# A change to a kernel

A Trainium2 kernel in Tile for eight cores. Each change is traced through the code before it is run; then its result is given, and at the end why.

## The inputs

From the reference program:

~~~python
kernel_name = 'mk_adj_resnorm_d2_adj_r2_e45fdf'
~~~

The reference program's inputs, by name, type and shape, before any split over the cores:

~~~text
x: bfloat16 [64, 128, 128]
adj: bfloat16 [64, 128, 128]
L0_gnn_widths: bfloat16 [20]
L0_gnn_offsets: bfloat16 [20]
L0_gnn_w_in2f: bfloat16 [128, 128]
L0_gnn_fw1: bfloat16 [20, 128]
L0_gnn_fb1: bfloat16 [128]
L0_gnn_fw2: bfloat16 [128, 128]
L0_gnn_fb2: bfloat16 [128]
L0_gnn_ow1: bfloat16 [128, 128]
L0_gnn_ob1: bfloat16 [128]
L0_gnn_ow2: bfloat16 [128, 128]
L0_gnn_ob2: bfloat16 [128]
L1_gnn_W: bfloat16 [128, 128]
L1_gnn_b: bfloat16 [128]
~~~

## The kernel

This version passes the check below. Parts that the changes do not touch are left out, as marked.

~~~python
import math
import concourse.bass as bass
import concourse.tile as tile
from concourse import mybir
from concourse.replica_groups import PhysicalAddress, get_dma_mask_from_physical, logical_to_physical_core_id
F32 = mybir.dt.float32
BF16 = mybir.dt.bfloat16
I16 = mybir.dt.int16
I32 = mybir.dt.int32
ACT = mybir.ActivationFunctionType
ALU = mybir.AluOpType
P = 128
B = 8
NS = 7
NO = 16
R = 20
LOG2 = math.log(2.0)
SQ = math.sqrt(math.pi) / 2
EPS = 1e-5
MAGIC = 1.5 * 2.0**23
CORES = [list(range(8))]
NC_ = 4
PE, AC, DV, PO = "pe", "act", "dve", "pool"
SLOTS = {"a": 1, "h": 2, "w": 2, "t": 4, "q": 1, "S": 3, "Z": 3}
HOP = {PE: 196, AC: 174, DV: 160, PO: 80}
class Plan:
    def __init__(self):
        self.ops, self.writers, self.tiles, self.rows, self.held = [], {}, {}, {}, {}
    def op(self, eng, cost, reads, writes, fn, tile=None, at=0, bias=0, row=None):
# ... lines 30 to 33 left out
        deps = [w for r in reads for w in self.writers.get(r, ())]
        deps += [w for r in writes for w in self.writers.get(r, ())]
        self.ops.append(dict(eng=eng, cost=cost, deps=sorted(set(deps)), fn=fn, at=at, tile=tile, bias=bias, prev=prev, keys=list(reads) + list(writes)))
# ... lines 37 to 40 left out
    def order(self):
        ops = self.ops
# ... lines 43 to 99 left out
def kernel(tc, ins, outs):
# ... lines 101 to 104 left out
    with tc.sbuf_pool(name="const", bufs=1) as cp, \
         tc.sbuf_pool(name="work", bufs=1) as wp, \
         tc.psum_pool(name="psum", bufs=1) as pp:
        def sb(name, shape, dt=BF16):
            return cp.tile(shape, dt, name=name)
# ... lines 110 to 112 left out
        prm = sb("prm", [R, P + 2])
        sp.dma_start(out=A[:, 0:4, :], in_=adj[:, 0:4, :])
        act.dma_start(out=A[:, 4:8, :], in_=adj[:, 4:8, :])
        sp.dma_start(out=prm[:, 0:P], in_=ins["L0_gnn_fw1"])
        sp.dma_start(out=prm[:, P:P + 1], in_=ins["L0_gnn_widths"].unsqueeze(1))
        sp.dma_start(out=prm[:, P + 1:P + 2], in_=ins["L0_gnn_offsets"].unsqueeze(1))
# ... lines 119 to 127 left out
        sp.dma_start(out=fb1[:], in_=ins["L0_gnn_fb1"].unsqueeze(1))
        sp.dma_start(out=fw2[:], in_=ins["L0_gnn_fw2"])
        sp.dma_start(out=rows[:, 0, :], in_=ins["L0_gnn_fb2"].unsqueeze(0))
        sp.dma_start(out=ow1[:], in_=ins["L0_gnn_ow1"])
        sp.dma_start(out=ob1[:], in_=ins["L0_gnn_ob1"].unsqueeze(1))
        sp.dma_start(out=ow2[:], in_=ins["L0_gnn_ow2"])
        sp.dma_start(out=rows[:, 1, :], in_=ins["L0_gnn_ob2"].unsqueeze(0))
        sp.dma_start(out=Wn[:], in_=ins["L1_gnn_W"])
        sp.dma_start(out=rows[:, 2, :], in_=ins["L1_gnn_b"].unsqueeze(0))
        ones = sb("ones", [P, P])
        avg = sb("avg", [P, P])
        ident = sb("ident", [P, P])
        halfpi = sb("halfpi", [P, 1], F32)
        zc = sb("zc", [P, 1], F32)
        epsc = sb("epsc", [P, 1], F32)
        mhalf = sb("mhalf", [P, 2], F32)
        nl = sb("nl", [P, 2, P])
# ... lines 145 to 151 stand in the diff
        KHI = K32[:].bitcast(BF16).rearrange("p (n t) -> p n t", t=2)
        c128 = sb("c128", [P, B, NS], I16)
        iotaS = sb("iotaS", [P, P, NS])
        tri = sb("tri", [P, P])
# ... lines 156 to 160 left out
        scl = sb("scl", [120, 1], F32)
        nbias = sb("nbias", [120, 1], F32)
        fw1_bd = sb("fw1_bd", [120, 6, P])
        AT = sb("AT", [P, B, P])
        ATf = AT[:].rearrange("p b i -> p (b i)")
# ... lines 166 to 169 left out
        dx = sb("dx", [P, 10, R, 6])
        sn = sb("sn", [P, 56], F32)
        YR = sb("YR", [P, B, 2, P])
        XT = sb("XT", [P, B, P])
        FT = sb("FT", [120, 10, P])
        fb1f = sb("fb1f", [P, 1], F32)
# ... lines 176 to 179 left out
        S0 = sb("S0", [P, 1])
        FB = sb("FB", [P, B, P])
        neg = sb("neg", [P, B, P])
        negc = sb("negc", [P, 1], F32)
# ... lines 184 to 194 stand in the diff
        OH = sb("OH", [P, B, P, NS])
        CW = sb("CW", [P, P])
        YC = sb("YC", [P, B, P])
        M = sb("M", [P, B, P])
# ... lines 199 to 209 left out
        ovc = sb("ovc", [P, 5], F32)
        ovb = sb("ovb", [P, 4])
        jrow = sb("jrow", [P, P], I16)
        OHJ = sb("OHJ", [P, B, P])
        ZO = sb("ZO", [P, P])
# ... lines 215 to 226 stand in the diff
        brow = sb("brow", [P, 2, P])
        rn = sb("rn", [P, B], F32)
        crow = sb("crow", [P, P])
        orow = sb("orow", [P, P])
        N = 2 * P
        EV = [sb(f"EV{c}", [P, 8, N]) for c in range(NC_)]
        AG = sb("AG", [P, NC_, N])
        ZW = sb("ZW", [P, P])
        ZT = sb("ZT", [P, P])
        T = {}
        pl = Plan()
        half = [pp.tile([P, 512], F32, name=f"half{k}") for k in range(2)]
        def ps(key, tag, shape=None, dt=F32):
# ... lines 240 to 245 left out
            T[key] = pp.tile(list(shape), dt, name=key.replace(".", "_"), tag=tag, bufs=SLOTS[tag])
            return T[key]
        def work(key, tag, shape, dt=BF16, bufs=4):
            T[key] = wp.tile(list(shape), dt, name=key.replace(".", "_"), tag=tag, bufs=SLOTS.get(tag, bufs))
# ... lines 250 to 252 left out
        def add(eng, cost, reads, writes, tile=None, at=0, bias=0, row=None):
            def deco(fn):
                pl.op(eng, cost, reads, writes, fn, tile, at, bias, row)
                return fn
            return deco
        def warm(t, n):
            for k in range(n):
                pe.matmul(t[:], lhsT=ones[:], rhs=ones[:].unsqueeze(1).to_broadcast([P, 4, P]), start=True, stop=True)
        for key, cost, fn in (
            ("ones", 141, lambda: dve.memset(ones[:], 1.0)),
            ("sel0", 385, lambda: dve.memset(sel6[:], 0.0)),
# ... lines 264 to 270 stand in the diff
            ("d80", 39, lambda: dve.memset(d8[:], 0.0)),
            ("FB", 335, lambda: dve.memset(FB[:], 0.0)),
            ("dr0", 39, lambda: dve.memset(dr[:], 0.0)),
        ):
            pl.op(DV, cost, [], [key], fn, bias=1e6 if key == "ones" else 0 if key in ("FB", "dr0") else 20000)
        for key, cost, fn in (
            ("ident", 238, lambda: pool.affine_select(out=ident[:], in_=ones[:], pattern=[[-1, P]], compare_op=ALU.is_equal,
# ... lines 278 to 286 left out
            ("tri", 238, lambda: pool.affine_select(out=tri[:], in_=ones[:], pattern=[[1, P]], compare_op=ALU.is_gt,
# ... lines 288 to 290 left out
            ("fb1f", 124, lambda: pool.tensor_copy(out=fb1f[:], in_=fb1[:])),
# ... lines 292 to 294 left out
        ):
            b = {"ident": 1e6, "K16": 9e5, "c128": 8e5, "iotaS": 7e5}.get(key, 0)
            pl.op(PO, cost, ["ones"], [key], fn, at={"fb1f": 6500, "ob1f": 9000}.get(key, 450), bias=b)
        @add(AC, 1283, [], ["sinld"], bias=1e6)
        def _():
            act.preload_act_table(ACT.Sin)
            act.dma_start(out=X[:], in_=ins["x"].rearrange("b i c -> i b c"))
        @add(DV, 131, ["ident"], ["selR"], bias=30000)
        def _():
            dve.tensor_copy(out=selR[:], in_=ident[0:R, 0:R].unsqueeze(2).to_broadcast([R, R, 6]))
        @add(DV, 131, ["ident", "sel0"], ["sel6"], bias=30000)
        def _():
            dve.tensor_copy(
                out=sel6[:].rearrange("p (a b) -> p a b", b=121)[:, :, 0:120].rearrange("p a (r u) -> p a r u", u=6)[:, :, :, 0],
                in_=ident[0:R, 0:R].unsqueeze(1).to_broadcast([R, 6, R]))
        ps("psw", "q")
        for h in range(2):
            @add(PE, 428 if h else 428 + 5 * 427, ["ident"] + (["psT"] if h else []), ["psT", f"psT{h}"], at=3600 if h else 650,
                 tile=("w", "psT") if h == 0 else None, bias=1e6)
            def _(h=h):
                if h == 0:
                    ps("psT", "w", (P, B, P), BF16)
                    warm(T["psw"], 5)
                for b in range(4 * h, 4 * h + 4):
                    pe.transpose(T["psT"][:, b, :], A[:, b, :], ident[:])
            @add(AC, 478, [f"psT{h}", "psT"], [f"AT{h}"], bias=1e6)
            def _(h=h):
                act.copy(out=AT[:, 4 * h:4 * h + 4, :], in_=T["psT"][:, 4 * h:4 * h + 4, :])
        for k in range(2):
            @add(PE, 330, ["sel6"], [f"psBD{k}"], at=4000, tile=("h", f"psBD{k}"))
            def _(k=k):
                t = ps(f"psBD{k}", "h")
                for u in range(3 * k, 3 * k + 3):
                    pe.matmul(t[0:120, (u % 3) * P:(u % 3 + 1) * P], lhsT=sel6[:, u * 120:(u + 1) * 120],
                              rhs=prm[:, 0:P], start=True, stop=True)
            @add(DV, 465, [f"psBD{k}"], [f"fw1{k}"])
            def _(k=k):
                dve.tensor_copy(out=fw1_bd[:, 3 * k:3 * k + 3, :].rearrange("p u g -> p (u g)"), in_=T[f"psBD{k}"][0:120, 0:3 * P])
        @add(PE, 350, ["AT0", "AT1", "selR", "ident"], ["psM"], at=5500, tile=("t", "psM"))
        def _():
            t = ps("psM", "t")
# ... lines 336 to 357 stand in the diff
                sl = slice(512 * h, 512 * h + 512)
                dve.scalar_tensor_tensor(out=KHI[:, sl, 1], in0=ATf[:, sl], scalar=5.0, in1=ATf[:, sl],
                                         op0=ALU.is_lt, op1=ALU.mult)
            @add(DV, 808, [f"K32{h}"], [f"K8{h}"])
            def _(h=h):
                for b in range(4 * h, 4 * h + 4):
                    dve.max(out=K8[:, b, :], in_=K32[:, b * P:(b + 1) * P])
        @add(DV, 98, ["K80", "K81", "d80"], ["d8"])
        def _():
            dve.tensor_scalar(out=d8[:, 0:56].rearrange("p (b s) -> p b s", s=NS), in0=K8h[:, :, 0:NS, 1], scalar1=0.0,
                              scalar2=None, op0=ALU.max)
        @add(DV, 381, ["d8"], ["dx"])
        def _():
            dve.tensor_copy(out=dx[:], in_=d8[:].rearrange("p (g u) -> p g u", u=6).unsqueeze(2).to_broadcast([P, 10, R, 6]))
        @add(AC, 1040, ["AT0", "AT1", "sinld", "halfpi"], ["SR"])
        def _():
            act.activation(YR[:, :, 1, :], AT[:], ACT.Sin, bias=halfpi[:], scale=-math.pi / 10)
        @add(AC, 233 + 1283, ["d8", "SR"], ["sn", "derf"], bias=1000)
        def _():
            act.activation(sn[:], d8[:, 0:56], ACT.Sin, bias=halfpi[:], scale=-math.pi / 10)
            act.preload_act_table(ACT.Derivative_Erf)
        for g, (g0, g1) in enumerate(((0, 4), (4, 8), (8, 10))):
            @add(PE, mm(128 * (g1 - g0)) + (427 * 3 if g == 0 else 0), ["dx", "ident"], [f"psD{g}"], tile=("h", f"psD{g}"))
            def _(g=g, g0=g0, g1=g1):
                t = ps(f"psD{g}", "h")
                if g == 0:
                    warm(t, 1)
                for q in range(g0, g1):
                    pe.matmul(t[0:120, (q - g0) * P:(q - g0 + 1) * P], lhsT=dx[:, q, :, :].rearrange("p r u -> p (r u)"),
                              rhs=ident[:], start=True, stop=True)
            @add(AC, 365 if g == 2 else 700, [f"psD{g}", "scl", "derf"], [f"FT{g}"] + ([] if g < 2 else []))
            def _(g=g, g0=g0, g1=g1):
                act.activation(FT[:, g0:g1, :].rearrange("p g n -> p (g n)"), T[f"psD{g}"][0:120, 0:(g1 - g0) * P],
                               ACT.Derivative_Erf, bias=nbias[:], scale=scl[:])
        @add(AC, 1283, ["FT0", "FT1", "FT2"], ["spld"])
        def _():
            act.preload_act_table(ACT.Softplus)
        @add(PE, 860, ["ident"], ["psX"], at=5500, tile=("w", "psX"))
        def _():
            t = ps("psX", "w", (P, B, P), BF16)
            for b in range(B):
                pe.transpose(t[:, b, :], X[:, b, :], ident[:])
        @add(AC, 904, ["psX"], ["XT"])
        def _():
            act.copy(out=XT[:], in_=T["psX"][:])
        for h in range(2):
            @add(PE, 428, ["XT"], [f"psY{h}"], at=6000, tile=("aw"[h], f"psY{h}"))
            def _(h=h):
                t = ps(f"psY{h}", "aw"[h])
                for b in range(4):
                    pe.matmul(t[:, b * P:(b + 1) * P], lhsT=XT[:, 4 * h + b, :], rhs=w_in[:], start=True, stop=True)
            @add(DV, 602, [f"psY{h}"], [f"Y{h}"])
            def _(h=h):
                dve.tensor_copy(out=YR[:, 4 * h:4 * h + 4, 0, :], in_=T[f"psY{h}"][:].rearrange("p (b f) -> p b f", f=P))
        @add(DV, 185, ["K80", "K81", "c128"], ["idx2"])
        def _():
            dve.tensor_tensor(out=idx2[:], in0=K8l[:, :, 0:NS, 0].unsqueeze(2).to_broadcast([P, B, 2, NS]),
                              in1=c128[:].unsqueeze(2).to_broadcast([P, B, 2, NS]), op=ALU.subtract)
# ... lines 416 to 424 left out
            def _(b=b):
                pool.tensor_tensor(out=YW[:, b, :, :], in0=YR[:, b, 0:1, :].to_broadcast([P, NS, P]),
                                   in1=w2[:, b, 0, :].unsqueeze(2).to_broadcast([P, NS, P]), op=ALU.mult)
# ... lines 428 to 433 left out
        for key, t, w, row, at in (("crow", crow, fw2, 0, 7500), ("orow", orow, ow2, 1, 9500)):
            @add(PE, 330, ["nl0", "nl1", "ones"], ["ps" + key], at=at, tile=("t", "ps" + key))
            def _(key=key, w=w, row=row):
                psC = ps("ps" + key, "t")
# ... lines 438 to 440 left out
            @add(AC, 158, ["ps" + key], [key + "h"])
            def _(key=key, t=t):
                act.copy(out=t[:], in_=T["ps" + key][:, 0:P])
            @add(DV, 202, [key + "h", "ps" + key], [key])
            def _(key=key, t=t):
                dve.tensor_tensor(out=t[64:128, :], in0=T["ps" + key][64:128, 0:P], in1=t[64:128, :], op=ALU.subtract)
        @add(PE, 60, ["fw10", "FT2"], ["psZ"], tile=("t", "psZ"))
        def _():
            pe.matmul(ps("psZ", "t")[:, 0:1], lhsT=fw1_bd[:, 2, :], rhs=FT[:, 9, 0:1], start=True, stop=True)
        @add(AC, 145, ["psZ", "spld", "fb1f"], ["S0"])
        def _():
            act.activation(S0[:], T["psZ"][:, 0:1], ACT.Softplus, bias=fb1f[:], scale=SQ)
        @add(PE, 115, ["S0", "crow", "avg"], ["psZ2"], tile=("t", "psZ2"))
        def _():
            t = ps("psZ2", "t")
            pe.matmul(t[:, 0:P], lhsT=avg[:], rhs=crow[:], start=True, stop=False)
            pe.matmul(t[:, 0:P], lhsT=S0[:, 0:1].to_broadcast([P, P]), rhs=fw2[:], start=False, stop=True)
        @add(AC, 158, ["psZ2"], ["CW"])
        def _():
            act.copy(out=CW[:], in_=T["psZ2"][:, 0:P])
        @add(DV, 602, ["CW", "Y0", "Y1"], ["YC"])
        def _():
            dve.tensor_tensor(out=YC[:], in0=YR[:, :, 0, :], in1=CW[:].unsqueeze(1).to_broadcast([P, B, P]), op=ALU.mult)
        @add(DV, 335, ["AT0", "AT1"], ["M"])
        def _():
            dve.tensor_scalar(out=M[:], in0=AT[:], scalar1=0.0, scalar2=None, op0=ALU.is_equal)
        span = [(u // 2, (0, 4) if u % 2 == 0 else (4, NS)) for u in range(2 * B)]
        for u, (b, (s0, s1)) in enumerate(span):
# ... lines 469 to 471 left out
            @add(PE, mm(n * P), ["fw10", "fw11"] + [f"FT{min(q // 24, 2)}" for q in qs], [f"pH{u}"], tile=("h", f"pH{u}"), row="pH")
            def _(u=u, qs=qs):
                t = ps(f"pH{u}", "h")
                for k, q in enumerate(qs):
                    pe.matmul(t[:, k * P:(k + 1) * P], lhsT=fw1_bd[:, q % 6, :], rhs=FT[:, q // 6, :], start=True, stop=True)
            @add(AC, 145 + 106 * n, [f"pH{u}", "fb1f", "spld"], [f"S{u}"], tile=("S", f"S{u}"), row="S")
            def _(u=u, n=n):
                t = work(f"S{u}", "S", [P, 512])
                act.activation(t[:, 0:n * P], T[f"pH{u}"][:, 0:n * P], ACT.Softplus, bias=fb1f[:], scale=SQ)
            @add(PE, mm(2 * n * P), [f"S{u}", "crow", "avg"], [f"pW{u}"], tile=("w", f"pW{u}"), row="pW")
            def _(u=u, n=n):
                t = ps(f"pW{u}", "w")
                pe.matmul(t[:, 0:n * P], lhsT=avg[:], rhs=crow[:].unsqueeze(1).to_broadcast([P, n, P]), start=True, stop=False)
# ... lines 485 to 491 stand in the diff
                                  in1=YW[:, b, s0:s1, :], op=ALU.mult)
            @add(PE, mm(n * P) + (115 if u % 4 == 3 else 0), [f"Z{u}", f"OH{b}"] + (["YC", "M"] if u % 4 == 3 else []), [f"psA{c}"],
                 tile=("a", f"psA{c}") if u % 4 == 0 else None, row="psA")
            def _(u=u, b=b, c=c, k=k, n=n, s0=s0):
                if u % 4 == 0:
                    ps(f"psA{c}", "a")
                t = T[f"psA{c}"]
                for s in range(n):
                    pe.matmul(t[:, k * P:(k + 1) * P], lhsT=T[f"Z{u}"][:, s, :], rhs=OH[:, b, :, s0 + s],
                              start=(u % 4 == 0 and s == 0), stop=False)
                if u % 4 == 3:
                    for kk in range(2):
                        pe.matmul(t[:, kk * P:(kk + 1) * P], lhsT=YC[:, 2 * c + kk, :], rhs=M[:, 2 * c + kk, :], start=False,
                                  stop=(kk == 1))
            if u % 4 == 3:
                @add(AC, 264, [f"psA{c}", "nf"], [f"AG{c}"])
                def _(c=c):
                    act.activation(AG[:, c, :], T[f"psA{c}"][:, 0:N], ACT.Copy, scale=nf[:])
        for b in range(B):
            @add(DV, 263, [f"K8{b // 4}"], ["KO"])
            def _(b=b):
                dve.scalar_tensor_tensor(out=KO[:, b, :], in0=K32[:, b * P:(b + 1) * P], scalar=K8[:, b, 7:8],
                                         in1=K32[:, b * P:(b + 1) * P], op0=ALU.is_lt, op1=ALU.mult)
        for d in range(len(pl.ops) - B, len(pl.ops)):
            pl.ops[d]["deps"] = [x for x in pl.ops[d]["deps"] if x < len(pl.ops) - B]
        @add(DV, 77, ["K80", "K81"], ["O8a"])
        def _():
            dve.max(out=O8[:, 0:8], in_=K8[:, :, 7])
        @add(DV, 1135, ["KO"], ["O8b"])
        def _():
            dve.max(out=O8[:, 8:16], in_=KO[:].rearrange("p b i -> p (b i)"))
        for k, o8 in enumerate(("O8a", "O8b")):
            @add(DV, 77, [o8], [f"ov{k}"])
            def _(k=k):
                dve.tensor_scalar(out=ov[:, 8 * k:8 * k + 8], in0=OHI[:, 8 * k:8 * k + 8, 1], scalar1=0.0, scalar2=0.0,
                                  op0=ALU.is_gt, op1=ALU.add, accum_out=cnt[:, k:k + 1])
        @add(DV, 70, ["ov0", "ov1"], ["cntb"])
        def _():
            dve.tensor_copy(out=cntb[:], in_=cnt[:])
        @add(DV, 77, ["ov0", "ov1"], ["big0"])
        def _():
            dve.tensor_scalar(out=big[:].rearrange("p k s -> p (k s)"), in0=ov[:], scalar1=-1000.0, scalar2=1000.0,
                              op0=ALU.mult, op1=ALU.add)
# ... lines 535 to 546 stand in the diff
        @add(PE, 60, ["cntb", "ffb", "ones"], ["psFl"], tile=("t", "psFl"))
        def _():
            t = ps("psFl", "t")
            for k, v in enumerate((cntb[:, 0:1], cntb[:, 1:2], ffb[:])):
                pe.matmul(t[:, 0:1], lhsT=ones[:], rhs=v, start=(k == 0), stop=(k == 2))
        @add(DV, 77, ["psFl"], ["nf"])
        def _():
            dve.tensor_scalar(out=nf[:], in0=T["psFl"][:, 0:1], scalar1=P + 0.5, scalar2=None, op0=ALU.is_lt)
        @add(DV, 77, ["psFl"], ["flag"])
        def _():
            dve.tensor_scalar(out=flag[:], in0=T["psFl"][:, 0:1], scalar1=P + 0.5, scalar2=None, op0=ALU.is_gt)
        def dense():
# ... lines 559 to 600 stand in the diff
            pe.matmul(psS[:, 0:1], lhsT=tri[:], rhs=cntb[:, 0:1], start=True, stop=False)
            pe.matmul(psS[:, 0:1], lhsT=tri[:], rhs=cntb[:, 1:2], start=False, stop=False)
            pe.matmul(psS[:, 1:2], lhsT=tri[:], rhs=cntb[:, 0:1], start=False, stop=False)
            pe.matmul(psS[:, 1:2], lhsT=tri[:], rhs=cntb[:, 1:2], start=False, stop=False)
            pe.matmul(psS[:, 1:2], lhsT=ident[:], rhs=cntb[:, 0:1], start=False, stop=True)
        @add(DV, 85, ["psS", "big"], ["posb"])
        def _():
            dve.tensor_tensor(out=posb[:].rearrange("p (k s) -> p k s", s=8),
                              in0=T["psS"][:, 0:2].unsqueeze(2).to_broadcast([P, 2, 8]), in1=big[:], op=ALU.add)
        @add(DV, 1135, ["posb", "iotaO"], ["PS"])
        def _():
            dve.tensor_tensor(out=PS[:], in0=iotaO[:], in1=posb[:].unsqueeze(1).to_broadcast([P, P, NO]), op=ALU.is_equal)
        @add(DV, 77, ["O8a", "O8b"], ["cb"])
        def _():
            dve.tensor_single_scalar(out=cb[:], in_=O16[:, :, 0], scalar=896, op=ALU.bitwise_and)
        @add(DV, 77, ["O8a", "O8b"], ["vals0"])
        def _():
            dve.tensor_copy(out=vals[:, :, 0], in_=OHI[:, :, 1])
        @add(DV, 77, ["cb"], ["vals2"])
        def _():
            dve.tensor_copy(out=vals[:, :, 2], in_=cb[:])
        @add(DV, 85, ["cb"], ["vals1"])
        def _():
            dve.tensor_tensor(out=vals[:, :, 1], in0=O16[:, :, 0], in1=cb[:], op=ALU.subtract)
        @add(PE, 920, ["PS", "vals0", "vals1", "vals2", "vals3"], ["psV"], tile=("t", "psV"))
        def _():
            t = ps("psV", "t")
            for s in range(NO):
                pe.matmul(t[:, 0:4], lhsT=PS[:, :, s], rhs=vals[:, s, :], start=(s == 0), stop=(s == NO - 1))
        @add(DV, 69, ["psV"], ["ovc"])
        def _():
            dve.tensor_copy(out=ovc[:, 0:4], in_=T["psV"][:, 0:4])
# ... lines 633 to 651 stand in the diff
            pe.matmul(t[:, 0:P], lhsT=ovb[:, 2:3].to_broadcast([P, P]), rhs=ident[:], start=True, stop=False)
            pe.matmul(t[:, 0:P], lhsT=ovb[:, 3:4].to_broadcast([P, P]), rhs=ident[:], start=False, stop=True)
        @add(DV, 198, ["psJ"], ["jrow"])
        def _():
            dve.tensor_copy(out=jrow[:], in_=T["psJ"][:, 0:P])
        @add(DV, 602, ["jrow", "jcolx"], ["OHJ"])
        def _():
            dve.tensor_tensor(out=OHJ[:], in0=jcolx[:], in1=jrow[:].unsqueeze(1).to_broadcast([P, B, P]), op=ALU.is_equal)
        @add(PE, 900, ["OHJ", "Y0", "Y1", "SR"], ["psG"], tile=("t", "psG"))
        def _():
            t = ps("psG", "t")
            for b in range(B):
                pe.matmul(t[:, 0:2 * P], lhsT=OHJ[:, b, :], rhs=YR[:, b, :, :].rearrange("p t f -> p (t f)"),
                          start=(b == 0), stop=(b == B - 1))
        @add(AC, 158, ["psG"], ["YG"])
        def _():
            act.copy(out=YG[:], in_=T["psG"][:, 0:P])
        @add(DV, 263, ["psG", "iota", "ovc"], ["wov0"])
        def _():
            dve.scalar_tensor_tensor(out=sg[:], in0=iota[:, 0:P], scalar=ovc[:, 1:2], in1=T["psG"][:, P:2 * P],
                                     op0=ALU.is_equal, op1=ALU.mult, accum_out=wov[:])
        @add(DV, 70, ["wov0"], ["wov"])
        def _():
            dve.tensor_tensor(out=wov[:], in0=wov[:], in1=wov[:], op=ALU.mult)
# ... lines 676 to 693 stand in the diff
            pe.matmul(t[:, 0:P], lhsT=avg[:], rhs=crow[:], start=True, stop=False)
            pe.matmul(t[:, 0:P], lhsT=So[:], rhs=fw2[:], start=False, stop=True)
        @add(DV, 202, ["pWo", "YG"], ["ZO"])
        def _():
            dve.tensor_tensor(out=ZO[:], in0=T["pWo"][:, 0:P], in1=YG[:], op=ALU.mult)
        @add(PE, 60, ["ZO"], ["psZT"], tile=("t", "psZT"))
        def _():
            pe.transpose(ps("psZT", "t", (P, P), BF16), ZO[:], ident[:])
        @add(AC, 158, ["psZT"], ["ZT"])
        def _():
            act.copy(out=ZT[:], in_=T["psZT"])
        @add(PE, 60, ["ZT"], ["psZW"], at=9500, tile=("t", "psZW"))
        def _():
            pe.matmul(ps("psZW", "t")[:, 0:P], lhsT=ZT[:], rhs=ow1[:], start=True, stop=True)
        @add(AC, 158, ["psZW", "nf"], ["ZW"])
        def _():
            act.activation(ZW[:], T["psZW"][:, 0:P], ACT.Copy, scale=nf[:])
        @add(PO, 1849, ["rn", "ident"], ["DG"])
        def _():
            pool.tensor_tensor(out=DG[:], in0=ident[:].unsqueeze(1).to_broadcast([P, B, P]),
                               in1=rn[:].unsqueeze(2).to_broadcast([P, B, P]), op=ALU.mult)
        for h in range(4):
            @add(PE, mm(256), ["DG"], [f"psN{h}"], tile=("t", f"psN{h}"))
            def _(h=h):
                t = ps(f"psN{h}", "t")
                for b in range(2):
                    pe.matmul(t[:, b * P:(b + 1) * P], lhsT=A[:, 2 * h + b, :], rhs=DG[:, 2 * h + b, :], start=True, stop=True)
            @add(AC, 264, [f"psN{h}"], [f"AN{h}"])
            def _(h=h):
                act.copy(out=AN[:, 2 * h:2 * h + 2, :].rearrange("p b f -> p (b f)"), in_=T[f"psN{h}"])
        @add(PE, 120, ["ident", "ones"], ["psWT"], at=11000, tile=("t", "psWT"))
        def _():
            pe.transpose(ps("psWT", "t", (P, P), BF16), Wn[:], ident[:])
        @add(AC, 316, ["psWT"], ["WT2"])
        def _():
            act.copy(out=WT2[:, 0, :], in_=T["psWT"])
            act.activation(WT2[:, 1, :], T["psWT"], ACT.Copy, scale=0.01)
        @add(PE, 60, ["ones"], ["psB"], at=11000, tile=("t", "psB"))
        def _():
            pe.matmul(ps("psB", "t")[:, 0:P], lhsT=ones[0:1, :], rhs=rows[:, 2, :], start=True, stop=True)
        @add(AC, 316, ["psB"], ["brow"])
        def _():
            act.activation(brow[:, 0, :], T["psB"][:, 0:P], ACT.Copy, scale=0.5)
            act.activation(brow[:, 1, :], T["psB"][:, 0:P], ACT.Copy, scale=0.005)
# ... lines 738 to 758 left out
                def _():
                    rs = work(key + ".rs", "rs", [P, 2], F32)
                    act.activation(rs[:], T[key + ".mv"][:, :, 1], ACT.Sqrt, bias=epsc[:], scale=1.0)
# ... lines 762 to 781 left out
        for c in range(NC_):
# ... lines 783 to 791 left out
            def _(c=c):
                t = work(f"S2.{c}", "S2", [P, N])
                act.activation(t[:], T[f"ps2.{c}"][:, 0:N], ACT.Softplus, bias=ob1f[:], scale=1.0)
# ... lines 795 to 807 left out
            @add(PE, mm(N), [f"X1.{c}", f"AN{c}"], [f"psG1.{c}"], tile=(tg, f"psG1.{c}"))
            def _(c=c, lo=lo, tg=tg):
                t = ps(f"psG1.{c}", tg)
                for b in range(2):
                    pe.matmul(t[:, b * P:(b + 1) * P], lhsT=T[f"X1.{c}"][:, b, :], rhs=AN[:, lo + b, :], start=True, stop=True)
            @add(AC, 264, [f"psG1.{c}"], [f"G1.{c}"])
            def _(c=c):
                act.copy(out=work(f"G1.{c}", "G1", [P, N])[:], in_=T[f"psG1.{c}"][:, 0:N])
            @add(PE, 3 * mm(N), [f"G1.{c}", "WT2", "brow", "avg"], [f"psO.{c}", f"psOd.{c}"], tile=(tg, f"psO.{c}"))
            def _(c=c, tg=tg):
                t = ps(f"psO.{c}", tg)
                pe.matmul(t[:, 0:N], lhsT=avg[:], rhs=brow[:, 0:1, :].to_broadcast([P, 2, P]), start=True, stop=False)
# ... lines 820 to 823 left out
            @add(AC, 264, [f"psO.{c}"], [f"U.{c}"])
            def _(c=c):
                act.activation(work(f"U.{c}", "U", [P, N])[:], T[f"psO.{c}"][:, 0:N], ACT.Relu, scale=0.99)
            @add(PE, 5 * mm(N), [f"G1.{c}", f"X1.{c}", "WT2", "brow", "avg", f"psOd.{c}"], [f"psQ.{c}"], tile=("qhwa"[c], f"psQ.{c}"))
            def _(c=c, tw=tw):
                t = ps(f"psQ.{c}", "qhwa"[c])
                pe.matmul(t[:, 0:N], lhsT=avg[:], rhs=brow[:, 1:2, :].to_broadcast([P, 2, P]), start=True, stop=False)
                for b in range(2):
                    for q in range(2):
                        pe.matmul(t[64 * b:64 * b + 64, q * P:(q + 1) * P], lhsT=ident[:, q:P:2], rhs=T[f"X1.{c}"][:, b, :],
# ... lines 834 to 838 left out
            @add(PE, mm(N), [f"U.{c}", "ident"], [f"psQ.{c}"])
            def _(c=c):
                pe.matmul(T[f"psQ.{c}"][:, 0:N], lhsT=ident[:], rhs=T[f"U.{c}"][:], start=False, stop=True)
            def src2(c=c):
                return [T[f"psQ.{c}"][:, q * P:(q + 1) * P] for q in range(2)]
            def dst2(c=c):
                return EV[c][:, 0, :].rearrange("p (t f) -> p t f", f=P)
            norm(f"psQ.{c}", src2, dst2, False)
            apply(f"psQ.{c}", f"OUT.{c}", src2, dst2, c)
            @add(PO, 100, [f"OUT.{c}"], [f"EV.{c}"], row="EV")
            def _(c=c):
                send(c)
        EN = mybir.EngineType
        ov_ = out.rearrange("(r c b) (h t) f -> c (b h) r (t f)", c=NC_, b=2, t=2)
        cc = None
        def send(c):
            for arm in tc.SwitchCoreId([EN.Pool, EN.SP]):
                rank = arm.logical % 8
                node = dict(node_id=arm.node_id_4)
# ... lines 858 to 863 left out
                else:
                    cc.wait_entry_barrier(synchronizes=[EV[c][:, 1:8, :]])
                    cc.wait_inc(cc.sems[c], sum(m.bit_count() for m in masks[1:]), acquire=[EV[c][:, 1:8, :]])
# ... lines 867 to 876 stand in the diff
~~~

## The check

Each version is built for the chip and then run in the instruction-level simulator with its race detector on. The run must end, and the outputs must be finite and agree with the reference within bounds. A version can fail by a data race, a semaphore race, a deadlock, NaN or inf, wrong values, a read of memory that it has not written, or a refusal by the build. The simulator fills memory that was never written with NaN and refuses most reads of bytes that still belong to an earlier tile. Tile gives a tile its slot at its first write; tiles of one tag take their slots in the order in which the code first writes them, while other ready work may be reordered; a deadlock over slots is found when the kernel is built. The race detector takes semaphore waits and drains, with what follows from them, as order. Queue order serves between TensorE's matmuls and transposes, except in the row-tile case below; on another engine it does not order a compute instruction's write after an earlier compute instruction's read, whatever the distance. It also counts as data races, when nothing orders them, two engines on one PSUM bank and 32-partition quadrant, reads included; two matmuls from different row tiles of one tiling mode into one bank and quadrant; and two Pool instructions in which different Q7 cores both read or both write the same 16 partitions, the cores being counted from each operand's start partition. A wait on an engine's compute instruction covers its earlier compute instructions. Most reads of SBUF or PSUM bytes last written under another tensor's name are refused, padding included.

## Change 1, to the kernel above

~~~diff
--- before.py
+++ after.py
@@ -145,7 +145,6 @@
         sel6 = sb("sel6", [R, 6 * 121])
         selR = sb("selR", [R, R, 6])
         d8 = sb("d8", [P, 60])
-        einv = sb("einv", [P, R], F32)
         hi = float(-0.69140625)
         K32 = sb("K32", [P, B * P], F32)
         K16 = K32[:].bitcast(I16).rearrange("p (n t) -> p n t", t=2)
@@ -184,11 +183,12 @@
         ffb = sb("ffb", [P, 1])
         nf = sb("nf", [P, 1], F32)
         flag = sb("flag", [P, 1], I32)
-        dr = sb("dr", [P, 66])
-        dxr = sb("dxr", [P, 11, R, 6])
-        FTr = sb("FTr", [120, 11, P])
-        wr = sb("wr", [P, 64], F32)
-        kr = sb("kr", [P, 64], F32)
+        dr = sb("dr", [P, 6])
+        dxr = sb("dxr", [P, R, 6])
+        yr = sb("yr", [P, P])
+        FTr = sb("FTr", [120, P])
+        wr = sb("wr", [P, 4], F32)
+        kr = sb("kr", [P, 4], F32)
         Sr = sb("Sr", [P, 512])
         Zr = sb("Zr", [P, 4, P])
         YW = sb("YW", [P, B, NS, P])
@@ -215,12 +215,9 @@
         OHI2 = sb("OHI2", [P, B * P])
         wov = sb("wov", [P, 1], F32)
         sg = sb("sg", [P, P])
-        dxo = sb("dxo", [P, R], F32)
-        FOT = sb("FOT", [P, R])
-        FO = sb("FO", [R, P])
+        FO = sb("FO", [120, P])
         So = sb("So", [P, P])
         YG = sb("YG", [P, P])
-        ro = sb("ro", [P, 2, R], F32)
         AN = sb("AN", [P, B, P])
         DG = sb("DG", [P, B, P])
         WT2 = sb("WT2", [P, 2, P])
@@ -264,7 +261,6 @@
             ("halfpi", 8, lambda: dve.memset(halfpi[:], math.pi / 2)),
             ("epsc", 8, lambda: dve.memset(epsc[:], EPS)),
             ("mhalf", 9, lambda: dve.memset(mhalf[:], -0.5)),
-            ("einv", 28, lambda: dve.memset(einv[:], math.exp(-1.0))),
             ("nl0", 141, lambda: dve.memset(nl[:, 0, :], hi)),
             ("nl1", 141, lambda: dve.memset(nl[:, 1, :], -LOG2 - hi)),
             ("avg", 141, lambda: dve.memset(avg[:], 1.0 / 64)),
@@ -336,22 +332,16 @@
             for b in range(B):
                 pe.matmul(t[:, b:b + 1], lhsT=AT[:, b, :], rhs=ones[:, 0:1], start=True, stop=True)
             pe.matmul(t[0:120, 8:10], lhsT=selR[:].rearrange("p r u -> p (r u)"), rhs=prm[:, P:P + 2], start=True, stop=True)
-            for k in range(2):
-                pe.matmul(t[:, 10 + k * R:10 + (k + 1) * R], lhsT=prm[:, P + k:P + k + 1].to_broadcast([R, P]),
-                          rhs=ident[0:R, 0:R], start=True, stop=True)
         @add(DV, 460, ["psM"], ["scl"])
         def _():
             t = T["psM"]
             dve.reciprocal(scl[:], t[0:120, 8:9])
             dve.tensor_scalar(out=scl[:], in0=scl[:], scalar1=math.sqrt(0.5), scalar2=None, op0=ALU.mult)
             dve.scalar_tensor_tensor(out=nbias[:], in0=t[0:120, 9:10], scalar=-1.0, in1=scl[:], op0=ALU.mult, op1=ALU.mult)
-        @add(DV, 500, ["psM"], ["ro", "rn"])
+        @add(DV, 80, ["psM"], ["rn"])
         def _():
             t = T["psM"]
-            dve.reciprocal(ro[:, 0, :], t[:, 10:10 + R])
             dve.reciprocal(rn[:], t[:, 0:B])
-            dve.tensor_copy(out=ro[:, 1, :], in_=t[:, 10 + R:10 + 2 * R])
-            dve.tensor_scalar(out=ro[:, 0, :], in0=ro[:, 0, :], scalar1=math.sqrt(0.5), scalar2=None, op0=ALU.mult)
         for h in range(2):
             @add(DV, 602, [f"AT{h}", "K16"], [f"K32{h}"])
             def _(h=h):
@@ -485,7 +475,7 @@
                 for s in range(n):
                     pe.matmul(t[:, s * P:(s + 1) * P], lhsT=T[f"S{u}"][:, s * P:(s + 1) * P], rhs=fw2[:], start=False,
                               stop=(s == n - 1))
-            @add(DV, 69 + 134 * n, [f"pW{u}", f"YW{b}"], [f"Z{u}"], tile=("Z", f"Z{u}"), row="Z")
+            @add(DV, 69 + 134 * n, [f"pW{u}", f"YW{b}"] + (["flag", "nf", "FB", "dr0"] if u == 2 else []), [f"Z{u}"], tile=("Z", f"Z{u}"), row="Z")
             def _(u=u, b=b, n=n, s0=s0, s1=s1):
                 t = work(f"Z{u}", "Z", [P, 4, P])
                 dve.tensor_tensor(out=t[:, 0:n, :], in0=T[f"pW{u}"][:, 0:n * P].rearrange("p (s f) -> p s f", f=P),
@@ -535,12 +525,17 @@
         @add(DV, 85, ["big0", "iota8"], ["big"])
         def _():
             dve.tensor_tensor(out=big[:], in0=big[:], in1=iota8[:], op=ALU.add)
-        @add(DV, 335, ["AT0", "AT1"], ["negc"])
-        def _():
-            dve.tensor_scalar(out=neg[:], in0=AT[:], scalar1=0.0, scalar2=0.0, op0=ALU.is_lt, op1=ALU.add, accum_out=negc[:])
-        @add(DV, 77, ["negc"], ["negm"])
-        def _():
-            dve.tensor_scalar(out=negc[:], in0=negc[:], scalar1=0.5, scalar2=1024.0, op0=ALU.is_gt, op1=ALU.mult)
+        @add(PO, 4090, ["AT0", "AT1"], ["negc"], bias=8000)
+        def _():
+            pool.tensor_scalar(out=neg[:], in0=AT[:], scalar1=0.0, scalar2=0.0, op0=ALU.is_lt, op1=ALU.add)
+        @add(PE, 400, ["negc", "ones"], ["psNg"], tile=("t", "psNg"))
+        def _():
+            t = ps("psNg", "t")
+            for b in range(B):
+                pe.matmul(t[:, 0:1], lhsT=neg[:, b, :], rhs=ones[:, 0:1], start=(b == 0), stop=(b == B - 1))
+        @add(DV, 77, ["psNg"], ["negm"])
+        def _():
+            dve.tensor_scalar(out=negc[:], in0=T["psNg"][:, 0:1], scalar1=0.5, scalar2=1024.0, op0=ALU.is_gt, op1=ALU.mult)
         @add(DV, 77, ["negm", "ov1"], ["ffb"])
         def _():
             dve.scalar_tensor_tensor(out=ffb[:], in0=ov[:, 15:16], scalar=1024.0, in1=negc[:], op0=ALU.mult, op1=ALU.add)
@@ -559,42 +554,36 @@
             q = T["psw"]
             rv = nc.values_load(flag[0:1, 0:1], min_val=0, max_val=1)
             with tc.If(rv != 0):
-                with tc.For_i(0, 16, 1) as r:
-                    dve.tensor_copy(out=dr[:, 0:64].rearrange("p (b s) -> p b s", s=8), in_=AT[:, :, bass.ds(r * 8, 8)])
-                    dve.tensor_copy(out=dxr[:], in_=dr[:].rearrange("p (g u) -> p g u", u=6).unsqueeze(2).to_broadcast([P, 11, R, 6]))
-                    dve.tensor_scalar(out=kr[:], in0=dr[:, 0:64], scalar1=0.1, scalar2=MAGIC, op0=ALU.mult, op1=ALU.add)
-                    dve.tensor_scalar(out=kr[:], in0=kr[:], scalar1=MAGIC, scalar2=None, op0=ALU.subtract)
-                    dve.scalar_tensor_tensor(out=wr[:], in0=kr[:], scalar=-10.0, in1=dr[:, 0:64], op0=ALU.mult, op1=ALU.add)
-                    dve.tensor_scalar(out=wr[:], in0=wr[:], scalar1=-5.0, scalar2=5.0, op0=ALU.max, op1=ALU.min)
-                    dve.tensor_scalar(out=kr[:], in0=wr[:], scalar1=-1.0, scalar2=None, op0=ALU.mult)
-                    dve.tensor_tensor(out=wr[:], in0=wr[:], in1=kr[:], op=ALU.max)
-                    act.preload_act_table(ACT.Sin)
-                    act.activation(wr[:], wr[:], ACT.Sin, bias=halfpi[:], scale=-math.pi / 10)
-                    dve.scalar_tensor_tensor(out=kr[:], in0=dr[:, 0:64], scalar=5.0, in1=wr[:], op0=ALU.is_lt, op1=ALU.mult)
-                    dve.tensor_tensor(out=wr[:], in0=kr[:], in1=wr[:], op=ALU.mult)
-                    act.preload_act_table(ACT.Derivative_Erf)
-                    for g in range(0, 11, 4):
-                        n = min(4, 11 - g)
-                        for k in range(n):
-                            pe.matmul(q[0:120, k * P:(k + 1) * P], lhsT=dxr[:, g + k, :, :].rearrange("p r u -> p (r u)"),
-                                      rhs=ident[:], start=True, stop=True)
-                        act.activation(FTr[:, g:g + n, :].rearrange("p g n -> p (g n)"), q[0:120, 0:n * P], ACT.Derivative_Erf,
-                                       bias=nbias[:], scale=scl[:])
-                    act.preload_act_table(ACT.Softplus)
-                    for g in range(16):
+                with tc.For_i(0, B, 1) as b:
+                    with tc.For_i(0, P, 4) as i:
+                        dve.tensor_copy(out=dr[:, 0:4].unsqueeze(1), in_=AT[:, bass.ds(b, 1), bass.ds(i, 4)])
+                        dve.tensor_copy(out=yr[:].unsqueeze(1), in_=YR[:, bass.ds(b, 1), 0, :])
+                        dve.tensor_copy(out=dxr[:], in_=dr[:].unsqueeze(1).to_broadcast([P, R, 6]))
+                        dve.tensor_scalar(out=kr[:], in0=dr[:, 0:4], scalar1=0.1, scalar2=MAGIC, op0=ALU.mult, op1=ALU.add)
+                        dve.tensor_scalar(out=kr[:], in0=kr[:], scalar1=MAGIC, scalar2=None, op0=ALU.subtract)
+                        dve.scalar_tensor_tensor(out=wr[:], in0=kr[:], scalar=-10.0, in1=dr[:, 0:4], op0=ALU.mult, op1=ALU.add)
+                        dve.tensor_scalar(out=wr[:], in0=wr[:], scalar1=-5.0, scalar2=5.0, op0=ALU.max, op1=ALU.min)
+                        dve.scalar_tensor_tensor(out=wr[:], in0=wr[:], scalar=-1.0, in1=wr[:], op0=ALU.mult, op1=ALU.max)
+                        act.preload_act_table(ACT.Sin)
+                        act.activation(wr[:], wr[:], ACT.Sin, bias=halfpi[:], scale=-math.pi / 10)
+                        dve.scalar_tensor_tensor(out=kr[:], in0=dr[:, 0:4], scalar=5.0, in1=wr[:], op0=ALU.is_lt, op1=ALU.mult)
+                        dve.tensor_tensor(out=wr[:], in0=kr[:], in1=wr[:], op=ALU.mult)
+                        act.preload_act_table(ACT.Derivative_Erf)
+                        pe.matmul(q[0:120, 0:P], lhsT=dxr[:].rearrange("p r u -> p (r u)"), rhs=ident[:], start=True, stop=True)
+                        act.activation(FTr[:], q[0:120, 0:P], ACT.Derivative_Erf, bias=nbias[:], scale=scl[:])
+                        act.preload_act_table(ACT.Softplus)
                         for k in range(4):
-                            pe.matmul(q[:, k * P:(k + 1) * P], lhsT=fw1_bd[:, (4 * g + k) % 6, :], rhs=FTr[:, (4 * g + k) // 6, :],
-                                      start=True, stop=True)
+                            pe.matmul(q[:, k * P:(k + 1) * P], lhsT=fw1_bd[:, k, :], rhs=FTr[:], start=True, stop=True)
                         act.activation(Sr[:], q[:], ACT.Softplus, bias=fb1f[:], scale=SQ)
                         pe.matmul(q[:], lhsT=avg[:], rhs=crow[:].unsqueeze(1).to_broadcast([P, 4, P]), start=True, stop=False)
                         for k in range(4):
                             pe.matmul(q[:, k * P:(k + 1) * P], lhsT=Sr[:, k * P:(k + 1) * P], rhs=fw2[:], start=False, stop=(k == 3))
                         for k in range(4):
-                            dve.scalar_tensor_tensor(out=Zr[:, k, :], in0=q[:, k * P:(k + 1) * P], scalar=wr[:, 4 * g + k:4 * g + k + 1],
-                                                     in1=YR[:, g // 2, 0, :], op0=ALU.mult, op1=ALU.mult)
+                            dve.scalar_tensor_tensor(out=Zr[:, k, :], in0=q[:, k * P:(k + 1) * P], scalar=wr[:, k:k + 1],
+                                                     in1=yr[:], op0=ALU.mult, op1=ALU.mult)
                         for k in range(4):
                             pe.matmul(q[:, k:k + 1], lhsT=Zr[:, k, :], rhs=ones[:, 0:1], start=True, stop=True)
-                        dve.tensor_copy(out=FB[:, g // 2, bass.ds(r * 8 + 4 * (g % 2), 4)], in_=q[:, 0:4])
+                        dve.tensor_copy(out=FB[:, bass.ds(b, 1), bass.ds(i, 4)], in_=q[:, 0:4].unsqueeze(1))
         @add(PE, 130, ["cntb", "tri", "ident"], ["psS"], tile=("t", "psS"))
         def _():
             psS = ps("psS", "t")
@@ -633,19 +622,9 @@
         @add(DV, 69, ["psV"], ["ovb"])
         def _():
             dve.tensor_copy(out=ovb[:], in_=T["psV"][:, 0:4])
-        @add(DV, 150, ["ovc", "ro"], ["dxo0"])
-        def _():
-            dve.scalar_tensor_tensor(out=dxo[:], in0=ro[:, 1, :], scalar=ovc[:, 0:1], in1=ro[:, 0, :], op0=ALU.subtract,
-                                     op1=ALU.mult)
-        @add(DV, 90, ["dxo0"], ["dxo"])
-        def _():
-            dve.tensor_tensor(out=dxo[:], in0=dxo[:], in1=dxo[:], op=ALU.mult)
         @add(DV, 70, ["ovc"], ["ovc4"])
         def _():
             dve.tensor_tensor(out=ovc[:, 4:5], in0=ovc[:, 1:2], in1=ovc[:, 2:3], op=ALU.add)
-        @add(PO, 3529, ["dxo", "einv"], ["FOT"])
-        def _():
-            pool.tensor_tensor(out=FOT[:], in0=einv[:], in1=dxo[:], op=ALU.pow)
         @add(PE, 115, ["ovb", "ident"], ["psJ"], tile=("t", "psJ"))
         def _():
             t = ps("psJ", "t")
@@ -676,18 +655,20 @@
         @add(DV, 456, ["wov", "ovc4"], ["OHI2"])
         def _():
             dve.tensor_scalar(out=OHI2[:], in0=iota[:], scalar1=ovc[:, 4:5], scalar2=wov[:], op0=ALU.is_equal, op1=ALU.mult)
-        @add(PE, 60, ["FOT", "ident"], ["psF"], tile=("t", "psF"))
-        def _():
-            pe.transpose(ps("psF", "t", (P, P), BF16)[0:R, :], FOT[:], ident[:])
-        @add(DV, 131, ["psF"], ["FO"])
-        def _():
-            dve.tensor_copy(out=FO[:], in_=T["psF"][0:R, :])
+        @add(PE, 60, ["ovb", "ident"], ["psF"], tile=("t", "psF"))
+        def _():
+            pe.matmul(ps("psF", "t")[0:120, 0:P], lhsT=ovb[:, 0:1].to_broadcast([P, 120]), rhs=ident[:], start=True, stop=True)
+        @add(AC, 2 * 1283 + 264, ["psF", "spld", "scl"], ["FO"])
+        def _():
+            act.preload_act_table(ACT.Derivative_Erf)
+            act.activation(FO[:], T["psF"][0:120, 0:P], ACT.Derivative_Erf, bias=nbias[:], scale=scl[:])
+            act.preload_act_table(ACT.Softplus)
         @add(PE, 60, ["FO"], ["pHo"], tile=("t", "pHo"))
         def _():
-            pe.matmul(ps("pHo", "t")[:, 0:P], lhsT=prm[:, 0:P], rhs=FO[:], start=True, stop=True)
-        @add(AC, 251, ["pHo", "spld"], ["So"])
-        def _():
-            act.activation(So[:], T["pHo"][:, 0:P], ACT.Softplus, bias=fb1f[:], scale=1.0)
+            pe.matmul(ps("pHo", "t")[:, 0:P], lhsT=fw1_bd[:, 0, :], rhs=FO[:], start=True, stop=True)
+        @add(AC, 251, ["pHo", "spld", "fb1f"], ["So"])
+        def _():
+            act.activation(So[:], T["pHo"][:, 0:P], ACT.Softplus, bias=fb1f[:], scale=SQ)
         @add(PE, 115, ["So", "crow"], ["pWo"], tile=("t", "pWo"))
         def _():
             t = ps("pWo", "t")
@@ -867,10 +848,8 @@
                     sp.dma_start(out=ov_[c], in_=EV[c][:])
         with tc.manual_schedule(engines={EN.PE, EN.Activation, EN.DVE, EN.Pool}):
             with tc.collective(replica_groups=CORES, shared_outs=[e[:] for e in EV], sems=NC_) as cc:
-                checked = False
                 for _, o in pl.order():
-                    if not checked and any(k.startswith("ps2.") for k in o["keys"]):
-                        checked = True
+                    if "Z2" in o["keys"]:
                         dense()
                     T["slot"] = o.get("slot")
                     o["fn"]()
~~~

### Trace

1. Hunks in order.
- `einv` goes: tile, memset and use.
- `dr`, `dxr`, `FTr`, `wr`, `kr` shrink, and `yr` [P, P] is new.
- `dxo`, `FOT`, `ro` go, and `FO` becomes [120, P].
- `psM` loses two matmuls. The DVE op after it keeps only `rn`.
- `Z2` gains the reads `flag`, `nf`, `FB`, `dr0`.
- The negative count moves to Pool (`neg`), PE (`psNg`, tag `t`) and DVE (`negc`).
- `dense()` loops over b and over i in steps of 4, on bank `psw`.
- The pow chain becomes matmul `psF`, a Derivative_Erf and `pHo` through `fw1_bd`.
- The call of `dense()` moves from before the first `ps2.` op to ops with key `Z2`. The `checked` guard is dropped.

2. Removed names. All go in the same diff. `prm[:, 0:P]` is still read by `psBD`, and `prm[:, P:P + 2]` by `psM`. SBUF shrinks overall, so no space sum is needed.

3. `psM` now writes columns 0..7 and rows 0..119 of columns 8..9. `reciprocal(rn[:], t[:, 0:B])` reads columns 0..7, all written by the eight matmuls. Each is its own group with `start=True`, which clears bits and not data, so earlier columns keep their values.

4. Negative count. `pool.tensor_scalar(out=neg[:], in0=AT[:], ...)` has SBUF operands only, so the ban on GpSimd in PSUM is not touched. Both operands start at partition 0, so each core stays on its own 16 partitions. `psNg` accumulates eight matmuls into column 0, `start` on b=0 and `stop` on b=7. Output row m holds the count over p and b of neg[p, b, m], and every row is written. `negm` turns it into 0 or 1024. Counts are now per column instead of per row, but `psFl` sums over all partitions, so the threshold P + 0.5 is crossed for the same inputs. `ffb` is at most 2048, exact in bf16.

5. `psF`: lhsT is `ovb[:, 0:1].to_broadcast([P, 120])`, rhs `ident`, so out[m, n] = ovb[n]. That is the value `ovc[:, 0:1]` held, because `vals` is a bf16 high half and selection is one-hot. `FO` applies scale `scl` and bias `nbias`, both [120, 1], as `FT` does. Row r*6+u carries basis r. `sel6` puts the diagonal at a*121 + 6r, which in slice a is row 6r + a. So `fw1_bd[:, 0, :]` picks rows 6r, and all u rows of `FO` agree. Derivative_Erf carries 2/sqrt(pi), and `scale=SQ` in `So` cancels it. The values agree with the old formula.

6. Table state. `FO` loads Derivative_Erf and restores Softplus inside one op, and reads `spld`, so no FT activation falls after it on the wrong table. No Sqrt load is printed, and the printed Sqrt activation belongs to `norm`, whose ops come after `ps2`.

7. `pHo` reads only key `FO`, yet uses `fw1_bd` slice 0. Could it be ordered before `fw10`? `FO` waits for `psF`, back through `ovb`, `psV`, `PS`, `posb`, `big`, `ov`, and KO and K8. `fw10` follows `psBD0` at 4000 and gates `psZ` and every `pH`. No edge enforces it, but the gap is several microseconds.

8. Inside `dense()`. First trip b=0, i=0: `dr[:, 0:4]` takes AT[:, 0, 0:4]; columns 4..5 are zero from `dr0`. `dxr` is [P, 20, 6], so lhsT has 120 columns. `q[0:120, 0:128]` goes to `FTr`. Four matmuls with `fw1_bd[:, k, :]`, k = 0..3, fill q's 512 columns. The avg matmul with `start=True` covers the bank before four additions. `FB[:, b, i..i+3]` is written. Middle trip b=3, i=64 writes columns 64..67; last trip b=7, i=124 writes 124..127. All indices are in range. The merged `(wr * -1) max wr` is the absolute value.

9. What must precede the new place of `dense()`? `Z2` depends on `pW2`, hence `crow`, `avg`, `S2`, `pH2`, `fw10`, `fw11`, FT and `scl`. `Y1`, which writes YR for b = 4..7, is not a key of `Z2`; within `dense()` it is read only in the taken branch. `psY1` is allowed from 6000 and `crow` only from 7500, so Y1 should come first. `psw` holds its own bank of tag `q`, whose later tile `psQ.0` is written long after. The open `psA0` group lies in another bank, so its bits survive.

10. Does `"Z2" in o["keys"]` fire once? Keys are reads plus writes. The DVE op writing `Z2` has it, and the PE op with reads `[f"Z{u}", f"OH{b}"]` at u=2 has it too. `psZ2` is a different string. So `dense()` is emitted twice. The second copy recomputes the same FB from unchanged AT and YR, before FB's consumers, and restores Softplus. It is waste, not a wrong value.

11. Does the added read of `flag` order anything? `deps = [w for r in reads for w in self.writers.get(r, ())]` runs when the op is added. The u loop stands above the ops that write `nf` and `flag`, so on that printed line their writer lists are empty for Z2. The AG op reads `nf` in the same forward way. Lines 30 to 33, 37 to 40 and the body of `order()` are left out, and whether they add forward edges cannot be told.

12. If no edge exists, is `flag` still first? Pool's `negc` can start once AT1 is ready, roughly 4.5 to 5 µs, and ends near 9 µs; its `bias=8000` pulls it forward. `psNg`, `negm`, `ffb`, `psFl` and `flag` add about 1.3 µs with hops, provided `ov1` is ready. `Z2` needs `YW1`, whose Pool form waits for `sn` and would follow `negc` on the same queue at about 1.9 µs per block. So Z2 may fall around 11 to 13 µs, after `flag` near 10.3 µs. The margin is thin, since KO and `O8b` take over 3 µs of DVE time and `flag` has no printed reader after it. A late `flag` would make `values_load` read unwritten bytes.

13. Slots. `Z2` waiting keeps `pW2` and perhaps `pW3` in tag `w`, while the flag chain uses only tag `t` and TensorE, DVE or Pool. No tile of `t` needs Z2 for its release in the printed lines, so no cycle is seen.

14. Weighing. Arithmetic, shapes, banks and table state hold. The double emission is harmless. The riskiest new access is `nc.values_load(flag[0:1, 0:1])` before Z2. Its intended closing line is the key list `["flag", "nf", "FB", "dr0"]`, whose force for forward names is not certain, with timing behind it. A pass is slightly favoured; the main alternative is a read of unwritten `flag`.

Verdict before the run: it passes the check (chance of passing: 54 in 100).

### Result

The version read memory that it had not written, or went out of bounds.

~~~text
concourse.bass_interp.WorkerFailure: Worker process crashed during simulation: 1 (exit code 1), 2 (exit code 1), 3 (exit code 1), 4 (exit code 1), 5 (exit code 1), 6 (exit code 1), 7 (exit code 1), 8 (exit code 1)
Worker 1 raised RuntimeError: Attempt to read data for sbuf tensor flag_170 (id: 57) accessed memory that's uninitialized
(The other workers' errors are in this exception's `raised`, and on stderr.)
~~~

## Trying a fix

Steps 11 and 12 found it: worker 1's uninitialized `flag_170` (id 57) is `flag` in `values_load`, placed before its writer, since `Z2` gained no edge. The `span` operations must be added after `flag`; `Y0` and `Y1` get edges too, and step 10's repeated call must go.

~~~diff
--- before.py
+++ after.py
@@ -456,5 +456,5 @@
             dve.tensor_scalar(out=M[:], in0=AT[:], scalar1=0.0, scalar2=None, op0=ALU.is_equal)
         span = [(u // 2, (0, 4) if u % 2 == 0 else (4, NS)) for u in range(2 * B)]
-        for u, (b, (s0, s1)) in enumerate(span):
+        def part(u, b, s0, s1):
             n = s1 - s0
             c, k = b // 2, b % 2
@@ -476,5 +476,5 @@
                     pe.matmul(t[:, s * P:(s + 1) * P], lhsT=T[f"S{u}"][:, s * P:(s + 1) * P], rhs=fw2[:], start=False,
                               stop=(s == n - 1))
-            @add(DV, 69 + 134 * n, [f"pW{u}", f"YW{b}"] + (["flag", "nf", "FB", "dr0"] if u == 2 else []), [f"Z{u}"], tile=("Z", f"Z{u}"), row="Z")
+            @add(DV, 69 + 134 * n, [f"pW{u}", f"YW{b}"] + (["flag", "nf", "FB", "dr0", "Y0", "Y1"] if u == 2 else []), [f"Z{u}"], tile=("Z", f"Z{u}"), row="Z")
             def _(u=u, b=b, n=n, s0=s0, s1=s1):
                 t = work(f"Z{u}", "Z", [P, 4, P])
@@ -551,4 +551,6 @@
         def _():
             dve.tensor_scalar(out=flag[:], in0=T["psFl"][:, 0:1], scalar1=P + 0.5, scalar2=None, op0=ALU.is_gt)
+        for u, (b, (s0, s1)) in enumerate(span):
+            part(u, b, s0, s1)
         def dense():
             q = T["psw"]
@@ -850,5 +852,5 @@
             with tc.collective(replica_groups=CORES, shared_outs=[e[:] for e in EV], sems=NC_) as cc:
                 for _, o in pl.order():
-                    if "Z2" in o["keys"]:
+                    if o["keys"][-1] == "Z2":
                         dense()
                     T["slot"] = o.get("slot")
~~~

With `flag` and `nf` already registered, `writers.get` gives `Z2` real edges, and the last key selects only its writer, so `dense()` follows `flag` once. The new edges may hold slots of tags `w`, `h`, `S` and `Z`, but the flag chain uses tag `t`. The left-out scheduler and a fault in the dynamic loops are the remaining risks, smaller than the evidence for the edge. Chance of passing: 77 in 100.

The patched version passed the check.

The run confirms that `flag` is now written before `values_load`; no chip run was made. The patch cures the fault and gives up free placement: `Z2` also waits for `Y1`, and each `AG` for `nf`. "`Z2` gained no edge" is too wide: `FB` and `dr0` gave edges. "must" is too strong twice: an edge from `flag` added to `Z2`'s `deps` afterwards might serve, if the left-out `order()` takes an edge from a later op, and by step 10's reasoning the second call changed no value. `Y0`, `Y1` and the single call were not tested alone. Of lines 469 to 471, now inside `part`, the patch prints two, and the third stays unseen.

## Why change 1 failed

The deciding rule is in the code: `deps = [w for r in reads for w in self.writers.get(r, ())]` looks up writers when the op is added, so a name whose writer comes later yields `()`. The planner could put `Z2` ahead of the `flag` op, and Tile then had no earlier write to wait for. In the earlier kernel the call stood before the first `ps2.` op.

A chip would branch on leftover bytes, so the fallback could be skipped or taken wrongly (not run).

The trace in hindsight. Step 12 went wrong. Step 11 had already quoted the deciding line and found the writer lists empty for the forward names, but then left it open whether unseen code adds forward edges. Step 12 replaced the missing edge with a time estimate: "So Z2 may fall around 11 to 13 µs, after `flag` near 10.3 µs." That assumed `ov1` was ready and that Pool would serve `negc` before the `YW` blocks. By its own numbers a slip of 0.7 to 2.7 µs reverses the order, and step 12 itself called the margin thin. Step 14 rightly named the read of `flag` as the riskiest new access, yet still favoured a pass.

Step 10 holds: the PE op reading `Z2` triggers a second `dense()`, which the patched version no longer emits. Step 9 noted that `Y1` is not a key of `Z2` and again let start times stand for the edge; the patched version adds it. Step 7 reasons the same way about `pHo`, which uses `fw1_bd` without the key `fw10`; the patched version still has no printed edge there.

To carry over. When a planner resolves dependencies as each op is added, check that every key newly listed as a read already has a registered writer at that point. A key whose writer is added later orders nothing, and an estimate of start times does not replace the edge.
